# Decoder layer: sparsified gated MLP, grouped cross-attention and routed low-rank experts

A Trainium2 kernel in raw Bass, and a series of changes to it. Each change is traced through the code, then its result is given.

The kernel runs six stages in order: gate and up projections, keys and values, down projection with norm, queries, attention, and the output projection with experts. The fp32 operands of the large projections and of attention are split into a high and a low part, and `product` accumulates three TensorE matmuls per block in PSUM. Each engine has its own queue, and counting semaphores such as `u_done`, `hT_done`, `q_done` and `s_done`, opened at `AHEAD` = 32, order the engines against each other. Apart from those that `small` places, the SBUF tiles sit at hand-chosen column addresses (`AT_RAW`, `AT_ABS`, `AT_R0`, `AT_R1`, `AT_C`, `AT_X`, `AT_S`, `AT_P`), so tiles of different stages share columns and rely on those counts. Some work of a later stage is issued early inside the stage before it, for example the first gate transposes between the two halves of the last values projection.

## The inputs

The reference program's inputs, by name, type and shape:

~~~text
x: float32 [4, 256, 512]
ctx_4096: float32 [4, 1601, 512]
mask_1x1xSxS2_ff0: float32 [1, 1, 256, 1601]
L0_attn_w_gate: float32 [1376, 512]
L0_attn_w_up: float32 [1376, 512]
L0_attn_w_down: float32 [512, 1376]
L0_xattn_Wq: float32 [4096, 512]
L0_xattn_Wk: float32 [1024, 512]
L0_xattn_Wv: float32 [1024, 512]
L0_xattn_Wo: float32 [512, 4096]
L0_xattn_q_norm_w: float32 [128]
L0_xattn_k_norm_w: float32 [128]
L0_ffn_route_w: float32 [8, 512]
L0_ffn_A: float32 [8, 16, 512]
L0_ffn_Bw: float32 [8, 512, 16]
~~~

## The kernel

This version passes the check below. Parts that the changes do not touch are left out, as marked.

~~~python
from contextlib import ExitStack
from dataclasses import dataclass
import concourse.bass as bass
from concourse import mybir
from concourse.alu_op_type import AluOpType as ALU
ACT = mybir.ActivationFunctionType
F32 = mybir.dt.float32
BF16 = mybir.dt.bfloat16
F32R = mybir.dt.float32r
U32 = mybir.dt.uint32
P = 128
B, S, D = 4, 256, 512
KV = 1601
I = 1376
H, G, HD = 32, 8, 128
E, R = 8, 16
T = B * S
TT = T // P
CT = D // P
NK = B * KV
DROP = I // 2
EPS = 1e-5
GW = 512
GB = (I + GW - 1) // GW
IP = (I + P - 1) // P * P
IC = (I + P - 1) // P
IR = I - (IC - 1) * P
KT = (NK + P - 1) // P
LAST_KEY = NK - P
SBUF_START = 16512
AT_IDENT = 0
AT_RAW = 128
AT_ABS = 5760
AT_R0 = 16768
AT_R1 = 28032
AT_C = 39296
AT_X = 43904
AT_S = 46976
AT_P = 49728
AT_SMALL = 52480
AT_END = 53208
def cols(ap, width=P):
    return ap.rearrange("(c p) n -> p c n", p=width)
AHEAD = 32
def done(step):
    return AHEAD + 1 + step
def landed(step):
    return 16 * (AHEAD + 1 + step)
def begin(eng, *sems):
    for x in sems:
        eng.sem_inc(x, AHEAD)
def begin_dma(eng, *sems):
    for x in sems:
        eng.sem_inc(x, 16 * AHEAD)
def wait_apart(eng, sem, value, passed):
    eng.wait_ge(sem, value)
    eng.sem_inc(passed, 1)
class Chain:
    def __init__(self, eng, sem, base=0):
        self.eng, self.sem, self.base, self.n = eng, sem, base, 0
    def done(self, ins):
        self.n += 1
        ins.then_inc(self.sem, 1)
    def wait(self, behind=0):
        self.eng.wait_ge(self.sem, self.base + self.n - behind)
    def wait_apart(self, passed):
        wait_apart(self.eng, self.sem, self.base + self.n, passed)
class Chip:
    def __init__(self, nc, ctx):
        self.nc, self.ctx, self.sems, self.small_at = nc, ctx, {}, AT_SMALL
        self.psum = ctx.enter_context(nc.psum_tensor("banks", [P, 8, 512], F32))
# ... lines 72 to 74 left out
    def sem(self, name):
        if name not in self.sems:
            self.sems[name] = self.ctx.enter_context(self.nc.semaphore(name))
        return self.sems[name]
    def at(self, name, shape, place, dt=F32):
        return self.nc.alloc_sbuf_tensor_at(name, shape, dt, offset=SBUF_START + 4 * place)
    def small(self, name, shape, dt=F32):
        n = 1
        for x in shape[1:]:
            n *= x
        place = self.small_at
        self.small_at += (n + 7) // 8 * 8
        assert self.small_at <= AT_END
        return self.at(name, shape, place, dt)
@dataclass
class Stage:
# ... lines 91 to 96 left out
def product(pe, out, a_hi, a_lo, b_hi, b_lo, start, stop):
    pe.matmul(out, a_hi, b_hi, start=start, stop=False)
    pe.matmul(out, a_hi, b_lo, start=False, stop=False)
    return pe.matmul(out, a_lo, b_hi, start=False, stop=stop)
def gate_and_up(chip, abs_s, xT, WgT, WuT, pS, keys):
    sem, psum, raw = chip.sem, chip.psum, chip.raw
    RAW = 4
    w_raw = raw[:, 0:RAW * I].rearrange("p (r n) -> p r n", r=RAW)
    w_hi = [chip.at(f"w_hi{m}", [P, CT, IP], place, F32R) for m, place in enumerate((AT_R0, AT_R1))]
    w_lo = [chip.at(f"w_lo{m}", [P, CT, IP], place + CT * IP, F32R) for m, place in enumerate((AT_R0, AT_R1))]
    x_raw = chip.at("x_raw", [P, 2, CT, P], AT_X)
    x_hi = chip.at("x_hi", [P, 2, CT, P], AT_X + 2 * D, F32R)
    x_lo = chip.at("x_lo", [P, 2, CT, P], AT_X + 4 * D, F32R)
    s_sb = chip.at("s_sb", [P, 2, I], AT_S)
    p_sb = chip.at("p_sb", [P, 2, I], AT_P)
    w_in = [sem(f"w_in{n}") for n in range(RAW)]
    w_hi_done, w_lo_done, ident_done = sem("w_hi_done"), sem("w_lo_done"), sem("ident_done")
# ... lines 114 to 118 left out
    def row(bank):
        return psum[:, bank:bank + GB, :].rearrange("p b n -> p (b n)")[:, 0:I]
    g_ps, u_ps = row(0), row(GB)
    weights = [cols(WgT), cols(WuT)]
    def sync(sp):
        def load_x(t, s):
            sp.dma_start(x_raw[:, s], cols(xT)[:, :, bass.ds(t * P, P)]).then_inc(x_in[s], 16)
        def store_p(t, s):
            sp.wait_ge(p_done, done(t))
            sp.dma_start(pS[t], p_sb[:, s]).then_inc(p_out[s], 16)
        for n in range(2 * CT):
            if n == 1:
# ... lines 131 to 158 left out
    def scalar(act):
        def split_x(t, s, i):
            act.wait_ge(x_in[s], landed(i))
            act.wait_ge(u_done, done(t - 2))
            act.copy(x_hi[:, s], x_raw[:, s]).then_inc(x_hi_done, 1)
        def silu(t, s):
            act.wait_ge(g_done, done(t))
            act.wait_ge(p_done, done(t - 2))
            act.activation(s_sb[:, s], g_ps, ACT.Silu).then_inc(s_done, 1)
        for n in range(2 * CT):
            act.wait_ge(w_in[n % RAW], 16 * (n // RAW + 1))
            act.copy(w_hi[n // CT][:, n % CT, 0:I], w_raw[:, n % RAW, :]).then_inc(w_hi_done, 1)
            if n == 0:
                split_x(0, 0, 0)
# ... lines 173 to 179 left out
    def vector(dve):
        for n in range(2 * CT):
            dve.wait_ge(w_hi_done, n + 1)
            dve.tensor_tensor(w_lo[n // CT][:, n % CT, 0:I], w_raw[:, n % RAW, :],
                              w_hi[n // CT][:, n % CT, 0:I].bitcast(F32), ALU.subtract).then_inc(w_lo_done, 1)
        def absolute(t, s):
            dve.wait_ge(s_done, done(t))
            dve.tensor_scalar(abs_s[:, t, :].bitcast(U32), s_sb[:, s].bitcast(U32),
                              0x7FFFFFFF, None, ALU.bitwise_and).then_inc(abs_done, 1)
        def gate(t, s, i):
            dve.wait_ge(u_done, done(t))
            dve.wait_ge(p_out[s], landed(i - 1))
            dve.tensor_tensor(p_sb[:, s], u_ps, s_sb[:, s], ALU.mult).then_inc(p_done, 1)
        with dve.Fori(0, TT // 2 - 1) as i:
            for s in range(2):
# ... lines 195 to 201 left out
    def tensor(pe):
        with pe.Fori(0, TT // 2) as i:
            for s in range(2):
                t = 2 * i + s
                pe.wait_ge(x_lo_done, done(t))
                for m, free, ready in ((0, s_done, g_done), (1, p_done, u_done)):
                    pe.wait_ge(free, done(t - 1))
                    for c in range(CT):
                        pe.wait_ge(w_lo_done, CT * m + c + 1)
                        for b in range(GB):
                            w = slice(b * GW, min((b + 1) * GW, I))
                            last = product(pe, (g_ps, u_ps)[m][:, w], x_hi[:, s, c], x_lo[:, s, c],
                                           w_hi[m][:, c, w], w_lo[m][:, c, w], c == 0, c == CT - 1)
                    last.then_inc(ready, 1)
    def open_counts(eng, which):
# ... lines 217 to 221 left out
            begin(eng, x_hi_done, s_done)
        if which == "vector":
            begin(eng, p_done, abs_done)
        if which == "tensor":
            begin(eng, g_done, u_done)
    return Stage(sync, gpsimd, scalar, vector, tensor, {"open": open_counts})
def key_banks(chip, s):
    return chip.psum[:, 2 * s:2 * s + 2, :].rearrange("p b n -> p (b n)")
def transpose_keys(pe, chip, k_sb, first, s):
    banks = key_banks(chip, s % 3)
    pe.wait_ge(chip.sem("k_sb_done"), done(first + s))
    for g in range(G):
        last = pe.transpose(banks[:, g * P:(g + 1) * P], k_sb[:, g * HD:(g + 1) * HD], chip.ident)
    last.then_inc(chip.sem("kT_done"), 1)
def wait_keys_stored(eng, chip):
    for s in range(2):
        eng.wait_ge(chip.sem(f"v_out{s}"), landed((KT - 1 - s) // 2))
        eng.wait_ge(chip.sem(f"kT_out{s}"), landed((KT - 1 - s) // 2))
def keys_and_values(chip, abs_s, k_sb, WkT, WvT, ctxT, kS, vS, down):
    sem, psum = chip.sem, chip.psum
    N = G * HD
    NB = N // 512
    RING = 3
    STEPS = KT // RING - 1
    assert KT == RING * (STEPS + 1)
    CHUNKS = 2 * NB * CT
    SLOTS = IC - 1
    raw = chip.raw.rearrange("p (r n) -> p r n", r=IC)
    w_raw, first_c = raw[:, 0:SLOTS], raw[:, SLOTS].rearrange("p (c n) -> p c n", c=CT)
    sources = (WkT, WvT)
    w_hi = [chip.at(f"kvw_hi{m}", [P, NB, CT, 512], place, F32R) for m, place in enumerate((AT_R0, AT_R1))]
    w_lo = [chip.at(f"kvw_lo{m}", [P, NB, CT, 512], place + NB * CT * 512, F32R)
            for m, place in enumerate((AT_R0, AT_R1))]
    TAIL = 2 * NB * CT * 512
    flags = chip.at("flags", [P, 2, I], AT_R0 + TAIL, BF16)
    order = chip.at("order", [P, I], AT_R0 + TAIL + I)
    c_raw = chip.at("c_raw", [P, RING, CT, P], AT_C)
    HI_AT, LO_AT = (5, 6, 3), (7, 8, 4)
    c_hi = [chip.at(f"c_hi{s}", [P, CT, P], AT_C + 512 * HI_AT[s], F32R) for s in range(RING)]
    c_lo = [chip.at(f"c_lo{s}", [P, CT, P], AT_C + 512 * LO_AT[s], F32R) for s in range(RING)]
    square = chip.at("square", [P, N], AT_X)
    v_sb = chip.at("v_sb", [P, 2, N], AT_S)
    kT_sb = chip.at("kT_sb", [P, 2, N], AT_P)
    ssq = chip.small("ssq", [P, RING, G])
    var = chip.small("var", [P, RING, G])
    rstd = chip.small("rstd", [P, RING, G])
    bit = chip.small("bit", [P, TT], U32)
    cand = chip.small("cand", [P, TT], U32)
    less = chip.small("less", [P, TT])
    below = chip.small("below", [P, TT], U32)
    thr = chip.small("thr", [P, TT], U32)
    n_less = chip.small("n_less", [P, TT])
    need = chip.small("need", [P, TT])
    equal = flags[:, 0]
    w_in = [sem(f"kvw_in{s}") for s in range(SLOTS)]
    w_hi_done, w_lo_done = sem("kvw_hi_done"), sem("kvw_lo_done")
    c_in = [sem(f"c_in{s}") for s in range(RING)]
    c_hi_done, c_lo_done = sem("c_hi_done"), sem("c_lo_done")
    k_done, v_done, kT_done = sem("k_done"), sem("v_done"), sem("kT_done")
    ssq_done, var_done, rstd_done = sem("ssq_done"), sem("var_done"), sem("rstd_done")
    k_sb_done, v_sb_done, kT_sb_done = sem("k_sb_done"), sem("v_sb_done"), sem("kT_sb_done")
    v_half, v_half_sb = sem("v_half"), sem("v_half_sb")
    v_out = [sem(f"v_out{s}") for s in range(2)]
    kT_out = [sem(f"kT_out{s}") for s in range(2)]
    chain = sem("bit_chain")
    pool_passed, dve_passed, sp_passed = sem("pool_passed_k"), sem("dve_passed_k"), sem("sp_passed_k")
    def k_banks(s):
        return key_banks(chip, s)
    v_bank = NB * RING
    v_ps = psum[:, v_bank:v_bank + NB, :].rearrange("p b n -> p (b n)")
    BODY = 2 * RING
    TRIPS = STEPS // 2
    LAST = KT - 1
# ... lines 295 to 300 left out
    def fresh(i, s):
        t = BODY * i + s
        return (LAST_KEY, KT * P - NK) if isinstance(i, int) and t == LAST else (t * P, 0)
    def is_tile(i, s):
        return not isinstance(i, int) or BODY * i + s < KT
    def c_source(i, s):
        return first_c if isinstance(i, int) and BODY * i + s == 0 else c_raw[:, s % RING]
    def load_w(sp, n):
        j = n % (CHUNKS // 2) // CT
        sp.dma_start(w_raw[:, n % SLOTS], cols(sources[n // (CHUNKS // 2)])[:, n % CT, j * 512:(j + 1) * 512]
                     ).then_inc(w_in[n % SLOTS], 16)
    def load_c(sp, i, s):
        sp.wait_ge(c_lo_done, done(BODY * i + s - RING))
        sp.dma_start(c_raw[:, s % RING], cols(ctxT)[:, :, bass.ds(fresh(i, s)[0], P)]).then_inc(c_in[s % RING], 16)
    def first_loads(sp):
        sp.dma_start(first_c, cols(ctxT)[:, :, 0:P]).then_inc(c_in[0], 16)
        for n in range(SLOTS):
            load_w(sp, n)
# ... lines 319 to 334 left out
        def step(i, s):
            if is_tile(i, s + RING):
                load_c(sp, i, s + RING)
            store(i, s)
# ... lines 339 to 344 left out
    def gpsimd(pool):
        def split_c(i, s):
            pool.wait_ge(c_hi_done, done(BODY * i + s))
            pool.tensor_tensor(c_lo[s % RING][:], c_source(i, s), c_hi[s % RING][:].bitcast(F32),
                               ALU.subtract).then_inc(c_lo_done, 1)
        def step(i, s):
# ... lines 351 to 362 left out
    def scalar(act):
        def split_c(i, s):
            act.wait_ge(c_in[s % RING], landed(2 * i + s // RING))
            act.wait_ge(v_done, done(BODY * i + s - RING))
            act.copy(c_hi[s % RING][:], c_source(i, s)).then_inc(c_hi_done, 1)
        split_c(0, 0)
        for n in range(CHUNKS):
# ... lines 370 to 376 left out
            m, j = n // (CHUNKS // 2), n % (CHUNKS // 2) // CT
            act.copy(w_hi[m][:, j, n % CT], w_raw[:, n % SLOTS]).then_inc(w_hi_done, 1)
        def squares(i, s):
            t = BODY * i + s
            act.wait_ge(k_done, done(t))
            act.wait_ge(ssq_done, done(t - 1))
            for g in range(G):
                at = slice(g * HD, (g + 1) * HD)
                last = act.activation(square[:, at], k_banks(s % RING)[:, at], ACT.Square,
                                      accum_out=ssq[:, s % RING, g:g + 1])
            last.then_inc(ssq_done, 1)
        def turned(i, s):
            act.wait_ge(kT_done, done(BODY * i + s))
            act.wait_ge(kT_out[s % 2], landed(BODY // 2 * i + s // 2 - 1))
            act.copy(kT_sb[:, s % 2], k_banks(s % RING)).then_inc(kT_sb_done, 1)
# ... lines 392 to 414 left out
    def split_weights(dve, chunks):
        for n in chunks:
            m, j = n // (CHUNKS // 2), n % (CHUNKS // 2) // CT
            dve.wait_ge(w_hi_done, n + 1)
            dve.tensor_tensor(w_lo[m][:, j, n % CT], w_raw[:, n % SLOTS], w_hi[m][:, j, n % CT].bitcast(F32),
                              ALU.subtract).then_inc(w_lo_done, 1)
    def vector(dve):
# ... lines 422 to 425 left out
        def count(at, tt, out):
            bits.wait(behind=1)
            bits.done(dve.tensor_scalar(flags[:, tt % 2], abs_s[:, tt], at[:, tt:tt + 1].bitcast(F32), 0.0,
                                        ALU.is_lt, ALU.add, accum_out=out[:, tt:tt + 1]))
# ... lines 430 to 493 left out
    def tensor(pe):
        def project(i, s, which, out, blocks=range(NB), first=False):
            for j in blocks:
                for c in range(CT):
                    if first:
                        pe.wait_ge(w_lo_done, CT * (NB * which + j) + c + 1)
                    last = product(pe, out[:, j * 512:(j + 1) * 512], c_hi[s % RING][:, c], c_lo[s % RING][:, c],
                                   w_hi[which][:, j, c], w_lo[which][:, j, c], c == 0, c == CT - 1)
            return last
        def keys(i, s, first=False):
            pe.wait_ge(c_lo_done, done(BODY * i + s))
            pe.wait_ge(kT_sb_done, done(BODY * i + s - RING))
            project(i, s, 0, k_banks(s % RING), range(NB), first).then_inc(k_done, 1)
        def values(i, s, first=False):
            pe.wait_ge(v_sb_done, done(BODY * i + s - 1))
            project(i, s, 1, v_ps, range(NB), first).then_inc(v_done, 1)
        def step(i, s):
            keys(i, s + 1)
            transpose_keys(pe, chip, k_sb, BODY * i, s)
            values(i, s + 1)
# ... lines 514 to 519 left out
        i, s = LAST // BODY, LAST % BODY
        keys(i, s)
        transpose_keys(pe, chip, k_sb, BODY * i, s - 1)
        pe.wait_ge(v_sb_done, done(LAST - 1))
        project(i, s, 1, v_ps, range(1)).then_inc(v_half, 1)
        pe.wait_ge(kT_sb_done, done(LAST - 1))
        down.early["transpose_gates"](pe, 0, 0)
        project(i, s, 1, v_ps, range(1, NB)).then_inc(v_done, 1)
    def open_counts(eng, which):
        if which == "sync":
            begin_dma(eng, *c_in, *v_out, *kT_out)
        if which == "gpsimd":
            begin(eng, c_lo_done, var_done, rstd_done)
        if which == "scalar":
            begin(eng, c_hi_done, ssq_done, v_sb_done, kT_sb_done)
        if which == "vector":
            begin(eng, k_sb_done)
        if which == "tensor":
            begin(eng, k_done, v_done, kT_done)
    return Stage(sync, gpsimd, scalar, vector, tensor, {
        "open": open_counts, "first_loads": first_loads, "loads": loads,
        "split_key_weights": lambda dve: split_weights(dve, range(CHUNKS // 2))})
def down_and_norm(chip, keep, x1T_hi, x1T_lo, x, WdT, pS, x1S, k_sb, queries):
    sem, psum, ident = chip.sem, chip.psum, chip.ident
    w_raw = chip.raw.rearrange("p (c n) -> p c n", c=IC)
    w_hi = chip.at("wd_hi", [P, IC, D], AT_R0, F32R)
    w_lo = chip.at("wd_lo", [P, IC, D], AT_R0 + IC * D, F32R)
    GN = IC * P
    hT_hi = [chip.at(f"hT_hi{s}", [P, GN], AT_C + GN * s, F32R) for s in range(2)]
    hT_lo = [chip.at(f"hT_lo{s}", [P, GN], AT_C + GN * (2 + s), F32R) for s in range(2)]
    p_sb = chip.at("pd_sb", [P, 2, GN], AT_R1 + 2 * CT * T)
    x_sb = chip.at("xd_sb", [P, 2, D], AT_X + 2 * 1024)
    y_sb = chip.at("yd_sb", [P, 2, D], AT_SMALL - 2 * D)
    x1_sb = chip.at("x1_sb", [P, 2, D], AT_X + 1024)
    stats = chip.small("stats_d", [P, 2, 6])
    mv = chip.small("mv_d", [P, 2, 2])
    rstd = chip.small("rstd_d", [P, 2])
    w_in = sem("wd_in")
    p_in = [sem(f"pd_in{s}") for s in range(2)]
    x_in = [sem(f"xd_in{s}") for s in range(2)]
    w_hi_done, w_pads, p_pads = sem("wd_hi_done"), sem("w_pads"), sem("p_pads")
    w_even, w_odd = sem("wd_lo_even"), sem("wd_lo_odd")
    chain = sem("chain_d")
    h_done, hT_done = sem("h_done"), sem("hT_done")
    hT_hi_done, hT_lo_done = sem("hT_hi_done"), sem("hT_lo_done")
    down_done, mv_done, rstd_done = sem("down_done"), sem("mv_done"), sem("rstd_done_d")
    x1_done, x1T_done, x1T_hi_done, x1T_lo_done = (sem("x1_done"), sem("x1T_done"), sem("x1T_hi_done"),
                                                   sem("x1T_lo_done"))
    x1_out = [sem(f"x1_out{s}") for s in range(2)]
    dve_passed = sem("dve_passed_d")
    def hT_ps(s):
        return psum[:, 3 * s:3 * s + 3, :].rearrange("p b n -> p (b n)")[:, 0:GN]
    def y_ps(s):
        return psum[:, 6 + s, :]
    FIRST, LAST = 1, TT - 4
    def steps(eng, step):
        step(0, 0)
        with eng.Fori(0, (LAST - FIRST + 1) // 2) as i:
            for m in range(FIRST, FIRST + 2):
                step(i, m)
        for m in range(LAST + 1, TT):
            step(0, m)
    def is_tile(i, m):
        return not isinstance(i, int) or 0 <= 2 * i + m < TT
    def rows(n):
        return P if n < IC - 1 else IR
    def wait_w_lo(eng, n):
        eng.wait_ge(w_odd if n % 2 else w_even, n // 2 + 1)
    def wait_all_w_lo(eng):
        wait_w_lo(eng, IC - 2)
        wait_w_lo(eng, IC - 1)
    def load_p(sp, t, s):
        sp.dma_start(p_sb[:, s, 0:I], pS[t]).then_inc(p_in[s], 16)
    def load_x(sp, t, s):
        sp.dma_start(x_sb[:, s], x[bass.ds(t * P, P), :]).then_inc(x_in[s], 16)
# ... lines 595 to 602 left out
        def store(i, m):
            sp.wait_ge(x1_done, done(2 * i + m))
            sp.dma_start(x1S[bass.ds((2 * i + m) * P, P), :], x1_sb[:, m % 2]).then_inc(x1_out[m % 2], 16)
# ... lines 606 to 618 left out
    def pad(pool):
        pool.memset(p_sb[:, :, I:GN], 0.0).then_inc(p_pads, 1)
    def gpsimd(pool):
        def root(i, m):
# ... lines 623 to 627 left out
        for n in range(1, IC, 2):
            pool.wait_ge(w_hi_done, n + 1)
            pool.tensor_tensor(w_lo[0:rows(n), n], w_raw[0:rows(n), n], w_hi[0:rows(n), n].bitcast(F32), ALU.subtract
                               ).then_inc(w_odd, 1)
        def step(i, m):
            if is_tile(i, m - 1):
                root(i, m - 1)
        steps(pool, step)
        root(0, TT - 1)
    def split_w(act, tiles):
        for n in tiles:
            if n == 0:
                act.wait_ge(w_in, 32)
            act.copy(w_hi[0:rows(n), n], w_raw[0:rows(n), n]).then_inc(w_hi_done, 1)
    def split_gates_hi(act, i, m):
        act.wait_ge(hT_done, done(2 * i + m))
        act.wait_ge(down_done, done(2 * i + m - 2))
        act.copy(hT_hi[m % 2][:], hT_ps(m % 2)).then_inc(hT_hi_done, 1)
    def scalar(act):
        def x1(i, m):
            act.wait_ge(x1T_done, done(2 * i + m))
            act.copy(x1T_hi[:, :, bass.ds((2 * i + m) * P, P)], y_ps(m % 2).rearrange("p (c n) -> p c n", c=CT)
                     ).then_inc(x1T_hi_done, 1)
# ... lines 651 to 661 left out
    def gates(dve, i, m):
        dve.wait_ge(p_in[m % 2], landed(i + m // 2))
        dve.tensor_tensor(p_sb[:, m % 2, 0:I], p_sb[:, m % 2, 0:I], keep[:, 2 * i + m], ALU.mult
                          ).then_inc(h_done, 1)
    def split_gates(dve, i, m):
        s = m % 2
        dve.wait_ge(hT_hi_done, done(2 * i + m))
        dve.tensor_tensor(hT_lo[s][:], hT_ps(s), hT_hi[s][:].bitcast(F32), ALU.subtract).then_inc(hT_lo_done, 1)
    def split_w_rest(dve, n):
        dve.wait_ge(w_hi_done, n + 1)
        dve.tensor_tensor(w_lo[0:rows(n), n], w_raw[0:rows(n), n], w_hi[0:rows(n), n].bitcast(F32), ALU.subtract
                          ).then_inc(w_even, 1)
    def vector(dve):
# ... lines 675 to 697 left out
        split_w_rest(dve, 2)
        dve.memset(w_hi[IR:P, IC - 1, :].bitcast(F32), 0.0).then_inc(w_pads, 1)
        dve.memset(w_lo[IR:P, IC - 1, :].bitcast(F32), 0.0).then_inc(w_pads, 1)
        split_w_rest(dve, 4)
# ... lines 702 to 727 left out
    def transpose_gates(pe, i, m):
# ... lines 729 to 732 left out
        for c in range(IC):
            last = pe.transpose(hT_ps(m % 2)[:, c * P:(c + 1) * P], p_sb[:, m % 2, c * P:(c + 1) * P], ident)
        last.then_inc(hT_done, 1)
    def tensor(pe):
# ... lines 737 to 794 left out
def queries(chip, x1T_hi, x1T_lo, WqT, qn, kn, qS, attention):
    sem, psum, ident = chip.sem, chip.psum, chip.ident
    HG = H // G
    W = HG * HD
    BODY = 2 * TT
    TRIPS = G // 2
    LAG = 3
    w_raw = chip.raw[:, 0:2 * CT * W].rearrange("p (r c n) -> p r c n", r=2, c=CT)
    SLOT = ((AT_S, AT_S + CT * W), (AT_R0, AT_R0 + CT * W))
# ... lines 804 to 826 left out
    def last_trip(i):
        return isinstance(i, int) and i == TRIPS - 1
    def last_group(i, s):
        return last_trip(i) and s >= TT
    def upcoming(i, s):
        if not last_trip(i) or s + LAG < TT:
            return s + LAG
        return s + LAG - 1 if TT <= s + LAG - 1 < BODY else None
    def bank(i, s):
        return 4 + s % 4 if last_group(i, s) else s % TT
    def load_w(sp, group, r):
        sp.dma_start(w_raw[:, r], cols(WqT)[:, :, bass.ds(group * W, W)]).then_inc(w_in[r], 16)
    def first_loads(sp):
        load_w(sp, 0, 0)
        load_w(sp, 1, 1)
    def norm_weights(sp):
        sp.dma_start(wn[:, 0:1], qn).then_inc(wn_in, 16)
        sp.dma_start(wn[:, 1:2], kn).then_inc(wn_in, 16)
# ... lines 845 to 876 left out
    def split_hi(act, i, r, c):
        act.wait_ge(w_in[r], landed(i))
        act.wait_ge(q_done, done(BODY * i + TT * (r + 1) - 1 - BODY))
        act.copy(w_hi[r][:, c], w_raw[:, r, c]).then_inc(w_hi_done, 1)
    def squares(act, i, s):
        n = BODY * i + s
        act.wait_ge(q_done, done(n))
        act.wait_ge(ssq_done, done(n - 2))
        for h in range(HG):
            last = act.activation(square[:, s % 2, h * HD:(h + 1) * HD], psum[:, bank(i, s), h * HD:(h + 1) * HD],
                                  ACT.Square, accum_out=ssq[:, s % TT, h:h + 1])
        last.then_inc(ssq_done, 1)
    def split_first_hi(act):
        for c in range(CT):
            split_hi(act, 0, 0, c)
# ... lines 892 to 903 left out
    def split_lo(dve, i, r, c):
        dve.wait_ge(w_hi_done, done(CT * (2 * i + r) + c))
        dve.tensor_tensor(w_lo[r][:, c], w_raw[:, r, c], w_hi[r][:, c].bitcast(F32), ALU.subtract
                          ).then_inc(w_lo_done, 1)
    def split_first_lo(dve):
# ... lines 909 to 937 left out
    def project(pe, i, s):
# ... lines 939 to 941 left out
        for c in range(CT):
            if t == 0:
                pe.wait_ge(w_lo_done, done(CT * (2 * i + r) + c))
            at = slice(t * P, (t + 1) * P)
            last = product(pe, psum[:, bank(i, s)], x1T_hi[:, c, at], x1T_lo[:, c, at], w_hi[r][:, c], w_lo[r][:, c],
                           c == 0, c == CT - 1)
        last.then_inc(q_done, 1)
# ... lines 949 to 973 left out
    return Stage(sync, gpsimd, scalar, vector, tensor, {
        "open": open_counts, "first_loads": first_loads, "norm_weights": norm_weights, "project": project,
        "split_first_hi": split_first_hi, "split_first_lo": split_first_lo, "squares": squares})
def attention(chip, mask, qS, kS, vS, oS, output):
    sem, psum, ident, raw = chip.sem, chip.psum, chip.ident, chip.raw
    ITEMS = B * G
    UNITS = 2 * ITEMS
    QT = 4
    QW = QT * P
    SB, SW = 4, 402
    KP = SB * SW
    PP = (KV + P - 1) // P * P
    NT = (KV + P - 1) // P
    KR = KV - (NT - 1) * P
    LAG = 3
    TB = 3
    RING = 4
    BODY = 4
    TRIPS = UNITS // BODY
    AT = {0: 1, 2: 2, 5: 3, 10: 0}
    INVERT_AT = {0: 0, 3: 1, 5: 2, 8: 3}
    BY_VECTOR = sorted((at + 1 + LAG) % NT for at in AT)
    BY_SCALAR = [kt for kt in range(NT) if kt not in BY_VECTOR]
    assert NT * BODY % RING == 0 and KP >= KV + KV % 2
    ends = [0, KP, KP + NT * HD, KP + NT * HD + 2 * QW]
    k_raw, v_raw, q_raw = (raw[:, a:b] for a, b in zip(ends, ends[1:]))
    minus_mask = chip.at("minus_mask", [P, S // P, KP], AT_ABS)
    p_sb = [chip.at("p_even", [P, QT, PP], 9088), chip.at("p_odd", [P, QT, PP], AT_R1)]
    def pair(name, shape, *places):
        return [chip.at(f"{name}{s}", [P, *shape], place, F32R) for s, place in enumerate(places)]
    k_hi = pair("k_hi", (SB, 512), AT_C, AT_R0)
    k_lo = pair("k_lo", (SB, 512), AT_C + SB * 512, AT_R0 + SB * 512)
    q_hi = pair("q_hi", (2 * QW,), AT_C + 2 * SB * 512, AT_R0 + 2 * SB * 512)
    q_lo = pair("q_lo", (2 * QW,), AT_C + 2 * SB * 512 + 2 * QW, 48768)
    v_hi = pair("v_hi", (NT * HD,), 45440, 49792)
    v_lo = pair("v_lo", (NT * HD,), 47104, AT_R1 + QT * PP)
    pT_hi = chip.at("pT_hi", [P, RING, QW], 36352, F32R)
    pT_lo = chip.at("pT_lo", [P, RING, QW], AT_R1 - RING * QW, F32R)
    o_sb = chip.at("o_sb", [P, 2, QW], 51456)
    t_min = chip.small("t_min", [P, 2 * QT])
    p_sum = chip.small("p_sum", [P, 2 * QT])
    p_inv = chip.small("p_inv", [P, 2 * QT])
    def t_bank(m):
        return psum[:, SB + m % (NT * BODY) % TB, :]
    mask_in, k_in, q_in, v_in = (sem(name) for name in ("mask_in", "k_in", "q_in", "v_in"))
    pads, mask_done = sem("pads_a"), sem("mask_done")
    kq_hi, kq_lo = sem("kq_hi"), sem("kq_lo")
    v_hi_done, v_lo_done = sem("v_hi_done"), sem("v_lo_done")
    s_done = sem("s_done_a")
    t_done, e_done, inv_done, p_done = sem("t_done"), sem("e_done"), sem("inv_done"), sem("p_done_a")
    pT_done, pT_lo_done = sem("pT_done"), sem("pT_lo_done")
    pT_hi_act, pT_hi_dve = sem("pT_hi_act"), sem("pT_hi_dve")
    pv_done = sem("pv_done")
    o_done = sem("o_done")
    o_out = [sem(f"o_out{s}") for s in range(2)]
    pool_passed, dve_passed = sem("pool_passed_a"), sem("dve_passed_a")
    o_ps = psum[:, SB + TB, :]
    def banked(ap):
        return ap.rearrange("p (b n) -> p b n", b=SB)
    def rows(kt):
        return P if kt < NT - 1 else KR
    def schedule(eng, position):
# ... lines 1036 to 1042 left out
    def last_trip(i):
        return isinstance(i, int) and i == TRIPS - 1
    def exists(i, u):
        return u < BODY or not last_trip(i)
    def scored(u, kt):
        return (u + 1, AT[kt]) if AT[kt] else (u + 2, 0)
    def transposed(u, kt):
        return (u, kt + LAG) if kt + LAG < NT else (u + 1, kt + LAG - NT)
    def tile(i, u, j):
        return QT * (BODY * i + u) + j
    def key_step(i, u, kt):
        return NT * (BODY * i + u) + kt
    def share_step(i, u, kt, share):
        return len(share) * (BODY * i + u) + share.index(kt)
    def split(raw, hi, lo, at):
        return raw[at], [x[at] for x in hi], [x[at] for x in lo]
    def keys(blocks):
        return split(banked(k_raw), [x[:, :, 0:SW] for x in k_hi], [x[:, :, 0:SW] for x in k_lo], (slice(0, P), blocks))
    def columns(a, b):
        return slice(0, P), slice(a, b)
    KQ = [keys(slice(0, SB // 2)), keys(slice(SB // 2, SB)), split(q_raw, q_hi, q_lo, columns(0, 2 * QW))]
    V = [split(v_raw, v_hi, v_lo, columns(0, NT * HD // 2)), split(v_raw, v_hi, v_lo, columns(NT * HD // 2, NT * HD))]
    SPLIT_AT = {1: 0, 4: 1, 9: 2}
# ... lines 1066 to 1072 left out
    def load_kq(sp, item):
        sp.dma_start(k_raw[:, 0:KV], kS[item % G, :, bass.ds(item // G * KV, KV)]).then_inc(k_in, 16)
        sp.dma_start(q_raw, qS[item]).then_inc(q_in, 16)
    def load_v(sp, item):
        sp.dma_start(v_raw[:, 0:(NT - 1) * HD].rearrange("p (t d) -> p t d", d=HD),
                     vS[bass.ds(item // G * KV, KV - KR), bass.ds(item % G * HD, HD)
                        ].rearrange("(t p) d -> p t d", p=P)).then_inc(v_in, 16)
    def load_last_v(sp, item):
        sp.dma_start(v_raw[0:KR, (NT - 1) * HD:NT * HD],
                     vS[bass.ds(item // G * KV + (KV - KR), KR), bass.ds(item % G * HD, HD)]
                     ).then_inc(v_in, 16)
# ... lines 1084 to 1088 left out
    def last_v(sp):
        sp.wait_ge(pads, 3)
        load_last_v(sp, 0)
    def sync(sp):
        def load_next_kq(item):
            sp.wait_ge(kq_lo, done(len(KQ) * item - 1))
            load_kq(sp, item)
        def load_next_v(item):
            sp.wait_ge(v_lo_done, done(len(V) * item - 1))
            load_v(sp, item)
            load_last_v(sp, item)
# ... lines 1100 to 1122 left out
        def do(pool, item, slot, n):
            raw, hi, lo = parts[n]
            pool.wait_ge(hi_done, done(len(parts) * item + n))
            pool.tensor_tensor(lo[slot], raw, hi[slot].bitcast(F32), ALU.subtract).then_inc(lo_done, 1)
        return do
    split_kq_lo, split_v_lo = split_lo(kq_hi, kq_lo, KQ), split_lo(v_hi_done, v_lo_done, V)
    def normalize(pool, i, u, j):
        at = p_sb[u % 2][:, j, 0:KV]
        wait_apart(pool, inv_done, done(tile(i, u, j)), pool_passed)
        n = QT * (u % 2) + j
        pool.tensor_scalar(at, at, p_inv[:, n:n + 1], 1.0, ALU.mult, ALU.mult).then_inc(p_done, 1)
# ... lines 1134 to 1153 left out
        def position(i, u, kt):
            if kt in INVERT_AT and exists(i, u + 1):
                normalize(pool, i, u + 1, INVERT_AT[kt])
            splits(i, u, kt, kq, v)
        def kq(item, slot, n):
            split_kq_lo(pool, item, slot, n)
        def v(item, slot, n):
            split_v_lo(pool, item, slot, n)
# ... lines 1162 to 1174 left out
    def exp(act, i, u, j):
        n = QT * (u % 2) + j
        at = p_sb[u % 2][:, j, 0:KV]
        act.wait_ge(t_done, done(tile(i, u, j)))
        act.activation(at, at, ACT.Exp, bias=t_min[:, n:n + 1], scale=-1.0, accum_out=p_sum[:, n:n + 1]
# ... lines 1180 to 1199 left out
        def kq(item, slot, n):
            split_kq_hi(act, item, slot, n)
        def v(item, slot, n):
            split_v_hi(act, item, slot, n)
# ... lines 1204 to 1220 left out
    def subtract_mask(dve, i, u, j, spare=0):
        n = QT * (u % 2) + j
        wait_apart(dve, s_done, done(tile(i, u, j)), dve_passed)
        dve.tensor_tensor_reduce(banked(p_sb[u % 2][:, j, 0:KP]), psum[:, 0:SB, 0:SW],
                                 banked(minus_mask[:, j % 2]), 1.0, 3.4028235e38, ALU.add, ALU.min, t_min[:, n:n + 1]
                                 ).then_inc(t_done, 1)
    def invert(dve, i, u, j):
        n = QT * (u % 2) + j
        dve.wait_ge(e_done, done(tile(i, u, j)))
        dve.reciprocal(p_inv[:, n:n + 1], p_sum[:, n:n + 1]).then_inc(inv_done, 1)
# ... lines 1231 to 1273 left out
    def score(pe, i, u, j):
# ... lines 1275 to 1277 left out
        pe.wait_ge(t_done, done(tile(i, u, j) - 1))
        for b in range(SB):
            last = product(pe, psum[:, b, 0:SW], q_hi[slot][:, q], q_lo[slot][:, q],
                           k_hi[slot][:, b, 0:SW], k_lo[slot][:, b, 0:SW], True, True)
        last.then_inc(s_done, 1)
    def early_tensor(pe, s):
# ... lines 1284 to 1289 left out
    def tensor(pe):
        def transpose_p(i, u, kt):
# ... lines 1292 to 1295 left out
            for j in range(QT):
                last = pe.transpose(t_bank(m)[0:rows(kt), P * j:P * (j + 1)],
                                    p_sb[u % 2][:, j, P * kt:P * kt + rows(kt)], ident)
            last.then_inc(pT_done, 1)
        def weigh_values(i, u, kt):
# ... lines 1301 to 1316 left out
            transpose_p(0, 0, kt)
        schedule(pe, position)
    def open_counts(eng, which):
        if which == "sync":
            begin_dma(eng, k_in, q_in, v_in, *o_out)
        if which == "gpsimd":
            begin(eng, v_lo_done, p_done)
        if which == "scalar":
            begin(eng, kq_hi, v_hi_done, e_done, pT_hi_act, o_done)
        if which == "vector":
            begin(eng, kq_lo, t_done, inv_done, pT_hi_dve, pT_lo_done)
        if which == "tensor":
            begin(eng, s_done, pT_done, pv_done)
    return Stage(sync, gpsimd, scalar, vector, tensor, {
        "open": open_counts, "first_loads": first_loads, "last_v": last_v, "gpsimd": early_gpsimd,
        "scalar": early_scalar, "vector": early_vector, "tensor": early_tensor})
def wait_attention_stored(eng, chip):
    for s in range(2):
        eng.wait_ge(chip.sem(f"o_out{s}"), landed(B * H // 2 - 1))
def output_and_experts(chip, oS, x1S, WoT, AT, routeT, BwT, out):
    sem, psum, ident, raw = chip.sem, chip.psum, chip.ident, chip.raw
    QUADS = H // 4
    JOINT = 2 * QUADS
    STEPS = TT * QUADS
    WR, OR = 3, 4
    W = 4 * P
    RING = 3
    LEAD = RING - 1
    w_raw = raw[:, 0:WR * 2 * D].rearrange("p (r h n) -> p r h n", r=WR, h=2)
    o_raw = raw[:, WR * 2 * D:WR * 2 * D + OR * W].rearrange("p (r n) -> p r n", r=OR)
    QUAD_AT = (AT_C, AT_C + 8 * D, AT_ABS, AT_ABS + 8 * D, AT_ABS + 16 * D, 25088, 25088 + 8 * D, 25088 + 16 * D)
    w_hi = [chip.at(f"wo_hi{c}", [P, 4, D], QUAD_AT[c], F32R) for c in range(QUADS)]
    w_lo = [chip.at(f"wo_lo{c}", [P, 4, D], QUAD_AT[c] + 4 * D, F32R) for c in range(QUADS)]
    o_hi = chip.at("o_hi", [P, RING, W], 22016, F32R)
    o_lo = chip.at("o_lo", [P, RING, W], 22016 + RING * W, F32R)
    y1_sb = chip.at("y1_sb", [P, 2, D], 18048)
    y2_sb = chip.at("y2_sb", [P, 2, D], 18048 + 2 * D)
    x2_sb = chip.at("x2_sb", [P, 2, D], 18048 + 4 * D)
    wh_sb = chip.at("wh_sb", [P, 2, E * R], 18048 + 6 * D)
    whT_sb = chip.at("whT_sb", [P, 2, P], 18048 + 6 * D + 2 * P)
    expert_in = chip.at("expert_in", [P, CT, E * R + E], 37376)
    expert_out = chip.at("expert_out", [P, D], 38016)
    x1_sb = chip.at("x1_in", [P, 2, D], 47488)
    x2T_sb = chip.at("x2T_sb", [P, 2, D], 47488 + 2 * D)
    out_sb = chip.at("out_sb", [P, 2, D], 47488 + 4 * D)
    stats = chip.small("stats", [P, 2, TT, 6])
    mv = chip.small("mv", [P, 2, TT, 2])
    rstd = chip.small("rstd_f", [P, 2, TT])
    rank = chip.small("rank", [P, E])
    best = chip.small("best", [P, TT])
    ranked = chip.small("ranked", [P, TT, E])
    first = chip.small("first", [P, TT])
    route = chip.small("route", [P, TT, E])
    w_in = [sem(f"wo_in{s}") for s in range(WR)]
    o_in = [sem(f"o_in{s}") for s in range(OR)]
    x1_in, expert_loaded, consts = [sem(f"x1_in{s}") for s in range(2)], sem("expert_loaded"), sem("consts")
    w_hi_done, w_lo_done = sem("wo_hi_done"), sem("wo_lo_done")
    o_hi_done, o_lo_done = sem("o_hi_done"), sem("o_lo_done")
    step_done = sem("step_done")
    chain = sem("chain_f")
    mv_done = [sem(f"mv_done_f{k}") for k in range(2)]
    rstd_done = [sem(f"rstd_done_f{k}") for k in range(2)]
    x2_done = sem("x2_done")
    x2T_done, x2T_sb_done, h_done, wh_done = sem("x2T_done"), sem("x2T_sb_done"), sem("h_done_f"), sem("wh_done")
    whT_done, whT_sb_done, f_done = sem("whT_done"), sem("whT_sb_done"), sem("f_done")
    out_done, out_out = sem("out_done"), [sem(f"out_out{s}") for s in range(2)]
    SUM, NORM, TURN, LOGITS, TURN_BACK, EXPERT, END = range(7)
    def summed(t):
        return JOINT if t < 2 else JOINT + (t - 1) * QUADS
    def phase(n, t):
        return n - summed(t) - (2 if t == 1 else 0)
    def y_bank(t):
        return psum[:, t % 3, :]
    x2T_ps, h_ps, whT_ps, f_ps = (psum[:, 3 + k, :] for k in range(4))
    SLOTS = range(STEPS + END + 1)
    def tile(n):
        return (n % 2, n // 2) if n < JOINT else (n // QUADS, n % QUADS)
    def load_w(sp, n):
        sp.dma_start(w_raw[:, n % WR], cols(WoT)[:, 2 * n:2 * n + 2, :]).then_inc(w_in[n % WR], 16)
    def load_o(sp, n):
        t, c = tile(n)
        sp.dma_start(o_raw[:, n % OR], oS[t // 2 * QUADS + c, t % 2]).then_inc(o_in[n % OR], 16)
    def load_x1(sp, t):
        sp.dma_start(x1_sb[:, t % 2], x1S[t * P:(t + 1) * P, :]).then_inc(x1_in[t % 2], 16)
# ... lines 1401 to 1434 left out
        def root(k, t):
            pool.wait_ge(mv_done[k], t + 1)
            pool.tensor_tensor(rstd[:, k, t:t + 1], mv[:, k, t, 1:2], chip.minus_half[:, 0:1], ALU.pow
                               ).then_inc(rstd_done[k], 1)
# ... lines 1439 to 1444 left out
    def split_hi(act, n):
        if n < JOINT:
            act.wait_ge(w_in[n % WR], 16 * (n // WR + 1))
            act.copy(w_hi[n // 2][:, n % 2 * 2:n % 2 * 2 + 2], w_raw[:, n % WR]).then_inc(w_hi_done, 1)
        act.wait_ge(o_in[n % OR], 16 * (n // OR + 1))
        if n >= RING:
            act.wait_ge(step_done, n - RING + 1)
        act.copy(o_hi[:, n % RING], o_raw[:, n % OR]).then_inc(o_hi_done, 1)
    def early_scalar(act, u, kt):
        if u == -1 and kt in (3, 7):
            split_hi(act, kt // 4)
# ... lines 1456 to 1466 left out
    def split_lo(dve, n):
        if n < JOINT:
            at = slice(n % 2 * 2, n % 2 * 2 + 2)
            dve.wait_ge(w_hi_done, n + 1)
            dve.tensor_tensor(w_lo[n // 2][:, at], w_raw[:, n % WR], w_hi[n // 2][:, at].bitcast(F32), ALU.subtract
                              ).then_inc(w_lo_done, 1)
        dve.wait_ge(o_hi_done, n + 1)
        dve.tensor_tensor(o_lo[:, n % RING], o_raw[:, n % OR], o_hi[:, n % RING].bitcast(F32), ALU.subtract
                          ).then_inc(o_lo_done, 1)
    def early_vector(dve, u, kt):
        if u == -1 and kt in (3, 7):
            split_lo(dve, kt // 4)
# ... lines 1479 to 1529 left out
    def tensor(pe):
        def multiply(n):
# ... lines 1532 to 1536 left out
            for h in range(4):
                if n < JOINT and t == 0 and h % 2 == 0:
                    pe.wait_ge(w_lo_done, 2 * c + h // 2 + 1)
                q = slice(h * P, (h + 1) * P)
                last = product(pe, y_bank(t), o_hi[:, r, q], o_lo[:, r, q], w_hi[c][:, h], w_lo[c][:, h],
                               c == 0 and h == 0, c == QUADS - 1 and h == 3)
            last.then_inc(step_done, 1)
# ... lines 1544 to 1576 left out
def decoder_layer(nc, x, xT, ctxT, mask, WgT, WuT, WdT, WqT, WkT, WvT, WoT, qn, kn, routeT, AT, BwT, out):
    pS = nc.dram_tensor("gated_products", (TT, P, I), F32).ap()
    kS = nc.dram_tensor("keys", (G, HD, NK), F32).ap()
    vS = nc.dram_tensor("values", (NK, G * HD), F32).ap()
    x1S = nc.dram_tensor("x1", (T, D), F32).ap()
    qS = nc.dram_tensor("queries", (B, G, HD, H // G, S), F32).ap()
    oS = nc.dram_tensor("attended", (B * H // 4, S // P, HD, 4 * P), F32).ap()
# ... lines 1584 to 1648 left out
def kernel(x, ctx_4096, mask_1x1xSxS2_ff0, L0_attn_w_gate, L0_attn_w_up, L0_attn_w_down, L0_xattn_Wq, L0_xattn_Wk,
# ... lines 1650 to 1653 left out
    def transposed(a, rows):
        return np.ascontiguousarray(np.asarray(a).reshape(rows, -1).T)
# ... lines 1656 to 1675 left out
    args = {name: nc.dram_tensor(name + "_in", a.shape, mybir.dt.from_np(a.dtype), kind="ExternalInput").ap()
            for name, a in arrays.items()}
    out = nc.dram_tensor("out", (T, D), F32, kind="ExternalOutput").ap()
# ... lines 1679 to 1682 left out
~~~

## The check

Each version is built for the chip and then run in the instruction-level simulator with its race detector on. The run must end, and the outputs must be finite and agree with the reference within bounds. A version can fail by a data race (a PSUM bank conflict among them), a semaphore race, a deadlock, NaN or inf, wrong values, a read of memory that it has not written, or a refusal by the build. The simulator fills memory that was never written with NaN and refuses most reads of bytes that still belong to an earlier tile.

## Change 1, to the kernel above

~~~diff
--- before.py
+++ after.py
@@ -1001,8 +1001,8 @@
     p_sb = [chip.at("p_even", [P, QT, PP], 9088), chip.at("p_odd", [P, QT, PP], AT_R1)]
     def pair(name, shape, *places):
         return [chip.at(f"{name}{s}", [P, *shape], place, F32R) for s, place in enumerate(places)]
-    k_hi = pair("k_hi", (SB, 512), AT_C, AT_R0)
-    k_lo = pair("k_lo", (SB, 512), AT_C + SB * 512, AT_R0 + SB * 512)
+    k_hi = pair("k_hi", (SB, 512), AT_C, AT_R0 - 40)
+    k_lo = pair("k_lo", (SB, 512), AT_C + SB * 512, AT_R0 - 40 + SB * 512)
     q_hi = pair("q_hi", (2 * QW,), AT_C + 2 * SB * 512, AT_R0 + 2 * SB * 512)
     q_lo = pair("q_lo", (2 * QW,), AT_C + 2 * SB * 512 + 2 * QW, 48768)
     v_hi = pair("v_hi", (NT * HD,), 45440, 49792)
~~~

The second-slot `k_hi` and `k_lo` tiles of `attention` move down by 40 columns, so `k_hi1` starts below `AT_R0`. Two things are to be checked: whether the last columns of `abs_s`, which end at `AT_R0`, have had their final read before `k_hi1` is first written, and whether `k_lo1` is first written only after `queries` has finished reading its slot 1 `w_hi` there.

`k_hi1` now covers columns 16728 to 18776, so the strip it shares with `abs_s` is `abs_s[:, 7, 1336:1376]`. `count` reads `abs_s` to find the selection, and `gates` applies it through `keep[:, 2 * i + m]`, tile 7 last. From that product comes x1T of tile 7, which `project` reads at `t` 7 of every group. ScalarE's split of item 1 first writes `k_hi1`, in attention's own schedule. Ahead of it on that queue stand the `squares` of queries, waiting `act.wait_ge(q_done, done(n))` up to n = 63. ScalarE's queue is strict FIFO (the Trainium skill, "PSUM — Partial Sum Buffer"), so the strip's last read is over.

`k_lo1` covers 18776 to 20824, and slot 1's `w_hi` ends at 18816: 40 columns of its block c = 3 are shared. `project` raises `q_done` only on its last matmul, behind all four c, so n = 63 closes group 7, the last user of slot 1. The writer of `k_lo1` first runs `pool.wait_ge(hi_done, done(len(parts) * item + n))`, which puts it behind the ScalarE split of the same part.

Verdict: it passes the check.

Result: the version passed the check.

## Change 2, on top of change 1

~~~diff
--- before.py
+++ after.py
@@ -249,16 +249,17 @@
     raw = chip.raw.rearrange("p (r n) -> p r n", r=IC)
     w_raw, first_c = raw[:, 0:SLOTS], raw[:, SLOTS].rearrange("p (c n) -> p c n", c=CT)
     sources = (WkT, WvT)
-    w_hi = [chip.at(f"kvw_hi{m}", [P, NB, CT, 512], place, F32R) for m, place in enumerate((AT_R0, AT_R1))]
+    W_AT = (AT_R0, AT_R1 + 64)
+    w_hi = [chip.at(f"kvw_hi{m}", [P, NB, CT, 512], place, F32R) for m, place in enumerate(W_AT)]
     w_lo = [chip.at(f"kvw_lo{m}", [P, NB, CT, 512], place + NB * CT * 512, F32R)
-            for m, place in enumerate((AT_R0, AT_R1))]
+            for m, place in enumerate(W_AT)]
     TAIL = 2 * NB * CT * 512
     flags = chip.at("flags", [P, 2, I], AT_R0 + TAIL, BF16)
     order = chip.at("order", [P, I], AT_R0 + TAIL + I)
-    c_raw = chip.at("c_raw", [P, RING, CT, P], AT_C)
-    HI_AT, LO_AT = (5, 6, 3), (7, 8, 4)
-    c_hi = [chip.at(f"c_hi{s}", [P, CT, P], AT_C + 512 * HI_AT[s], F32R) for s in range(RING)]
-    c_lo = [chip.at(f"c_lo{s}", [P, CT, P], AT_C + 512 * LO_AT[s], F32R) for s in range(RING)]
+    c_raw = chip.at("c_raw", [P, RING, CT, P], AT_C - 32)
+    SLOT_AT = (AT_C + 5 * 512 - 8, AT_C + 3 * 512 - 24, AT_C + 7 * 512)
+    c_hi = [chip.at(f"c_hi{s}", [P, CT, P], SLOT_AT[s], F32R) for s in range(RING)]
+    c_lo = [chip.at(f"c_lo{s}", [P, CT, P], SLOT_AT[s] + 512, F32R) for s in range(RING)]
     square = chip.at("square", [P, N], AT_X)
     v_sb = chip.at("v_sb", [P, 2, N], AT_S)
     kT_sb = chip.at("kT_sb", [P, 2, N], AT_P)
@@ -1344,11 +1345,12 @@
     LEAD = RING - 1
     w_raw = raw[:, 0:WR * 2 * D].rearrange("p (r h n) -> p r h n", r=WR, h=2)
     o_raw = raw[:, WR * 2 * D:WR * 2 * D + OR * W].rearrange("p (r n) -> p r n", r=OR)
-    QUAD_AT = (AT_C, AT_C + 8 * D, AT_ABS, AT_ABS + 8 * D, AT_ABS + 16 * D, 25088, 25088 + 8 * D, 25088 + 16 * D)
+    QUAD_AT = (AT_C - 88, AT_C + 8 * D - 24, AT_ABS - 64, AT_ABS + 8 * D - 48, AT_ABS + 16 * D - 8,
+               24832 + 256 - 80, 25088 + 8 * D - 56, 25088 + 16 * D - 40)
     w_hi = [chip.at(f"wo_hi{c}", [P, 4, D], QUAD_AT[c], F32R) for c in range(QUADS)]
     w_lo = [chip.at(f"wo_lo{c}", [P, 4, D], QUAD_AT[c] + 4 * D, F32R) for c in range(QUADS)]
-    o_hi = chip.at("o_hi", [P, RING, W], 22016, F32R)
-    o_lo = chip.at("o_lo", [P, RING, W], 22016 + RING * W, F32R)
+    o_hi = chip.at("o_hi", [P, RING, W], 21888, F32R)
+    o_lo = chip.at("o_lo", [P, RING, W], 21888 + RING * W, F32R)
     y1_sb = chip.at("y1_sb", [P, 2, D], 18048)
     y2_sb = chip.at("y2_sb", [P, 2, D], 18048 + 2 * D)
     x2_sb = chip.at("x2_sb", [P, 2, D], 18048 + 4 * D)
~~~

The second K/V weight pair moves up 64 columns, `c_raw`, the `c_hi`/`c_lo` slots and the output weight and `o_hi`/`o_lo` tiles are re-placed. Two things are to be checked: whether `kvw_lo1` shares no columns with `pd_sb` while the last `project` still reads it, and whether `c_hi[2]` and `c_lo[2]` of the last tile are fully read before `hT_hi[0]` or `hT_lo[0]` overwrites any of them.

`kvw_lo1` starts at 28032 + 64 + 4096 = 32192 and ends at 36288. `pd_sb` stays at `AT_R1 + 2 * CT * T` = 36224. The 64 shared columns are the head of `pd_sb` slot 0 and the tail of `w_lo[1][:, 1, 3]`, which `project` reads for the values of every tile from tile 0 on. At the last tile PE runs block 0, then `down.early["transpose_gates"](pe, 0, 0)`, then `project(i, s, 1, v_ps, range(1, NB))`. The transposes take `pd_sb` slot 0, so `load_p`, which has no wait of its own, has to land before them. The project behind them still reads those 64 columns. The DMA write is therefore not ordered behind the weight reads, and gated products replace weights.

Tile 50 uses slot 50 % 3 = 2: `c_hi[2]` is 42880 to 43392, inside `hT_lo[0]` at 42112 to 43520. `split_gates` waits for `hT_hi_done`, which hangs on the transposes and not on the remaining project. That is a second fault. It is met later, because its write needs the transposes, and they need the load.

Verdict: it fails with a data race.

Result: the version failed with a data race.

~~~text
RaceCondition: Single-core race (core 0)
WRITE(pd_sb_131) without proper synchronization with prior op READ(kvw_lo1_141) which is PE instruction #623, but this WRITE is only synchronized with PE instructions through #576. The current op is SDMA packets on HWDGE queue of SP (qSPDynamicHW) engines 0,1,2,3,4,5,6,7,8,9,10,11,12,13,14,15 (#47 on engine 0).
Prior Instruction I-6148 :  PE Matmult out=[dt.float32@banks_set+3584:[[4096, 128], [1, 512]]] in=[dt.float32r@kvw_lo1_141_set+3584:[[4096, 128], [1, 512]], dt.float32r@c_hi0_145_set+384:[[512, 128], [1, 128]]] start_tensor_calc=False stop_tensor_calc=False tile_size=(128, 128) tile_position=(0, 0) 
[cut]
~~~

## Change 3, to the kernel above

~~~diff
--- before.py
+++ after.py
@@ -547,7 +547,7 @@
     GN = IC * P
     hT_hi = [chip.at(f"hT_hi{s}", [P, GN], AT_C + GN * s, F32R) for s in range(2)]
     hT_lo = [chip.at(f"hT_lo{s}", [P, GN], AT_C + GN * (2 + s), F32R) for s in range(2)]
-    p_sb = chip.at("pd_sb", [P, 2, GN], AT_R1 + 2 * CT * T)
+    p_sb = chip.at("pd_sb", [P, 2, GN], AT_R1 + 2 * CT * T + P)
     x_sb = chip.at("xd_sb", [P, 2, D], AT_X + 2 * 1024)
     y_sb = chip.at("yd_sb", [P, 2, D], AT_SMALL - 2 * D)
     x1_sb = chip.at("x1_sb", [P, 2, D], AT_X + 1024)
~~~

The `pd_sb` tile of `down_and_norm` moves up by `P` columns, leaving a gap after the K/V weights in the `AT_R1` region. Two things are to be checked: whether `pd_sb` at its new end stays clear of `c_raw` and every other tile live beside it, and whether `pad` and the first `load_p` write those columns only after `gate_and_up` has finished reading `w_lo[1]`.

`pd_sb` holds 2 * 1408 = 2816 columns, now 36352 to 39168. Below it `kvw_lo1` ends at 36224. Above it `c_raw`, and later `hT_hi[0]`, begin at `AT_C` = 39296. `wd_lo` ends at 28032, and `xd_sb`, `x1_sb` and `yd_sb` lie from 44928 upward. The move adds only 39040 to 39168, which none of these tiles holds.

`w_lo[1]` lies at 33664 to 39296 in four blocks of 1408. The slot 0 load writes 36352 to 37728, in blocks c = 1 and c = 2. `pad` writes at offset 1248 of blocks 2 and 3, where the kernel above wrote at offset 1120. Both offsets fall in the `b` = 2 slice, 1024 to 1376, so the same matmuls read them. The last of these, in tile 7's c = 3, is followed in the same `product` by the matmul that carries `last.then_inc(ready, 1)`. PE raises `u_done` nowhere earlier in the tile, so an order against any of these reads covers them all. `load_p` reads `pS` back on the queue of `store_p`, whose eighth store waits for `p_done`, raised behind `dve.wait_ge(u_done, done(t))`.

Verdict: it passes the check.

Result: the version passed the check.

## Change 4, on top of change 3

This one passes the check and is taken as given; later changes start from it.

~~~diff
--- before.py
+++ after.py
@@ -249,16 +249,17 @@
     raw = chip.raw.rearrange("p (r n) -> p r n", r=IC)
     w_raw, first_c = raw[:, 0:SLOTS], raw[:, SLOTS].rearrange("p (c n) -> p c n", c=CT)
     sources = (WkT, WvT)
-    w_hi = [chip.at(f"kvw_hi{m}", [P, NB, CT, 512], place, F32R) for m, place in enumerate((AT_R0, AT_R1))]
+    W_AT = (AT_R0, AT_R1 + 64)
+    w_hi = [chip.at(f"kvw_hi{m}", [P, NB, CT, 512], place, F32R) for m, place in enumerate(W_AT)]
     w_lo = [chip.at(f"kvw_lo{m}", [P, NB, CT, 512], place + NB * CT * 512, F32R)
-            for m, place in enumerate((AT_R0, AT_R1))]
+            for m, place in enumerate(W_AT)]
     TAIL = 2 * NB * CT * 512
     flags = chip.at("flags", [P, 2, I], AT_R0 + TAIL, BF16)
     order = chip.at("order", [P, I], AT_R0 + TAIL + I)
-    c_raw = chip.at("c_raw", [P, RING, CT, P], AT_C)
-    HI_AT, LO_AT = (5, 6, 3), (7, 8, 4)
-    c_hi = [chip.at(f"c_hi{s}", [P, CT, P], AT_C + 512 * HI_AT[s], F32R) for s in range(RING)]
-    c_lo = [chip.at(f"c_lo{s}", [P, CT, P], AT_C + 512 * LO_AT[s], F32R) for s in range(RING)]
+    c_raw = chip.at("c_raw", [P, RING, CT, P], AT_C - 32)
+    SLOT_AT = (AT_C + 5 * 512 - 8, AT_C + 7 * 512, AT_C + 3 * 512 - 24)
+    c_hi = [chip.at(f"c_hi{s}", [P, CT, P], SLOT_AT[s], F32R) for s in range(RING)]
+    c_lo = [chip.at(f"c_lo{s}", [P, CT, P], SLOT_AT[s] + 512, F32R) for s in range(RING)]
     square = chip.at("square", [P, N], AT_X)
     v_sb = chip.at("v_sb", [P, 2, N], AT_S)
     kT_sb = chip.at("kT_sb", [P, 2, N], AT_P)
@@ -1344,11 +1345,12 @@
     LEAD = RING - 1
     w_raw = raw[:, 0:WR * 2 * D].rearrange("p (r h n) -> p r h n", r=WR, h=2)
     o_raw = raw[:, WR * 2 * D:WR * 2 * D + OR * W].rearrange("p (r n) -> p r n", r=OR)
-    QUAD_AT = (AT_C, AT_C + 8 * D, AT_ABS, AT_ABS + 8 * D, AT_ABS + 16 * D, 25088, 25088 + 8 * D, 25088 + 16 * D)
+    QUAD_AT = (AT_C - 88, AT_C + 8 * D - 24, AT_ABS - 64, AT_ABS + 8 * D - 48, AT_ABS + 16 * D - 8,
+               24832 + 256 - 80, 25088 + 8 * D - 56, 25088 + 16 * D - 40)
     w_hi = [chip.at(f"wo_hi{c}", [P, 4, D], QUAD_AT[c], F32R) for c in range(QUADS)]
     w_lo = [chip.at(f"wo_lo{c}", [P, 4, D], QUAD_AT[c] + 4 * D, F32R) for c in range(QUADS)]
-    o_hi = chip.at("o_hi", [P, RING, W], 22016, F32R)
-    o_lo = chip.at("o_lo", [P, RING, W], 22016 + RING * W, F32R)
+    o_hi = chip.at("o_hi", [P, RING, W], 21888, F32R)
+    o_lo = chip.at("o_lo", [P, RING, W], 21888 + RING * W, F32R)
     y1_sb = chip.at("y1_sb", [P, 2, D], 18048)
     y2_sb = chip.at("y2_sb", [P, 2, D], 18048 + 2 * D)
     x2_sb = chip.at("x2_sb", [P, 2, D], 18048 + 4 * D)
~~~

## Change 5, on top of change 4

~~~diff
--- before.py
+++ after.py
@@ -256,8 +256,8 @@
     TAIL = 2 * NB * CT * 512
     flags = chip.at("flags", [P, 2, I], AT_R0 + TAIL, BF16)
     order = chip.at("order", [P, I], AT_R0 + TAIL + I)
-    c_raw = chip.at("c_raw", [P, RING, CT, P], AT_C - 32)
-    SLOT_AT = (AT_C + 5 * 512 - 8, AT_C + 7 * 512, AT_C + 3 * 512 - 24)
+    c_raw = chip.at("c_raw", [P, RING, CT, P], AT_C)
+    SLOT_AT = (AT_C + 3 * 512 + 8, AT_C + 5 * 512 + 24, AT_R1 + TAIL + P)
     c_hi = [chip.at(f"c_hi{s}", [P, CT, P], SLOT_AT[s], F32R) for s in range(RING)]
     c_lo = [chip.at(f"c_lo{s}", [P, CT, P], SLOT_AT[s] + 512, F32R) for s in range(RING)]
     square = chip.at("square", [P, N], AT_X)
@@ -1002,8 +1002,8 @@
     p_sb = [chip.at("p_even", [P, QT, PP], 9088), chip.at("p_odd", [P, QT, PP], AT_R1)]
     def pair(name, shape, *places):
         return [chip.at(f"{name}{s}", [P, *shape], place, F32R) for s, place in enumerate(places)]
-    k_hi = pair("k_hi", (SB, 512), AT_C, AT_R0)
-    k_lo = pair("k_lo", (SB, 512), AT_C + SB * 512, AT_R0 + SB * 512)
+    k_hi = pair("k_hi", (SB, 512), AT_C, AT_R0 - 40)
+    k_lo = pair("k_lo", (SB, 512), AT_C + SB * 512, AT_R0 - 40 + SB * 512)
     q_hi = pair("q_hi", (2 * QW,), AT_C + 2 * SB * 512, AT_R0 + 2 * SB * 512)
     q_lo = pair("q_lo", (2 * QW,), AT_C + 2 * SB * 512 + 2 * QW, 48768)
     v_hi = pair("v_hi", (NT * HD,), 45440, 49792)
~~~

The `c_raw` tile returns to `AT_C`, `c_hi`/`c_lo` slots 0 and 1 move, slot 2 goes into the `AT_R1` region, and second-slot `k_hi`/`k_lo` move down 40 columns. Two things are to be checked: whether `load_p` fills `pd_sb` only after the last `project` has read `c_hi[2]` and `c_lo[2]`, and whether `c_hi[2]` is first written after `gate_and_up` finishes reading `w_lo[1]`.

`SLOT_AT[2]` is `AT_R1 + TAIL + P` = 28032 + 8192 + 128 = 36352, exactly where `pd_sb` starts. `c_hi[2]`, 36352 to 36864, and `c_lo[2]`, up to 37376, both lie in `pd_sb` slot 0, which `load_p` fills to 37728. `split_c` on ScalarE writes `c_hi[2]` after two waits, `c_in` and `v_done` of three tiles before; neither counts `p_in`, the semaphore of the load. `load_p` itself waits for nothing.

No order could serve both. Tile 50 uses slot 2, and its values come in two halves with `down.early["transpose_gates"](pe, 0, 0)` between them. The transposes need gated products in `pd_sb` slot 0, while `project(i, s, 1, v_ps, range(1, NB))` behind them needs `c_hi[2]` and `c_lo[2]` in the same columns. The DMA write and ScalarE's copy into `c_hi[2]` meet unordered, and one destroys the other's data.

The first write of `c_hi[2]`, for tile 2, falls on blocks c = 1 and c = 2 of `w_lo[1]`, whose reads close with `u_done` of tile 7. That place does not decide: the clash with `pd_sb` stands for the later tiles of slot 2.

Verdict: it fails with a data race.

Result: the version failed with a data race.

~~~text
RaceCondition: Single-core race (core 0)
WRITE(c_hi2_147) without proper synchronization with prior op WRITE(pd_sb_131) that updates pd_in0 to 528, but this WRITE only waited on pd_in0 >= 0. The prior op is SDMA packets on HWDGE queue of SP (qSPDynamicHW) engines 0,1,2,3,4,5,6,7,8,9,10,11,12,13,14,15 (#47 on engine 0).
Prior Instruction I-301 :  SP DMACopy out=[dt.float32@pd_sb_131_set:[[2816, 128], [1, 1376]]] in=[dt.float32@gated_products_set:[[1376, 128], [1, 1376]]] queue=qSPDynamicHW mode=Copy oob_is_err=True cce_op=AluOpType.bypass single_packet=False ant_dge_precooked=True  update:S[pd_in0]+=16
Current Instruction I-1975 : ACT TensorCopy wait:S[v_done]>=R[Activation_tmp_1947] out=[dt.float32r@c_hi2_147_set:[[512, 128], [1, 512]]] in=[dt.float32@c_raw_144_set+1024:[[1536, 128], [1, 512]]]  update:S[c_hi_done]++1
~~~
